# A change to a kernel

A Trainium2 kernel in raw Bass. Each change is traced through the code before it is run; then its result is given, and at the end why.

## The inputs

The reference program's inputs, by name, type and shape:

~~~text
L0_attn_x: float32 [16, 512, 256]
L0_attn_Wr: float32 [256, 256]
L0_attn_Wk: float32 [256, 256]
L0_attn_Wv: float32 [256, 256]
L0_attn_Wo: float32 [256, 256]
L0_attn_W1: float32 [1024, 256]
L0_attn_b1: float32 [1024]
L0_attn_W2: float32 [256, 1024]
L0_attn_b2: float32 [256]
L0_attn_ln1_g: float32 [256]
L0_attn_ln1_b: float32 [256]
L0_attn_ln2_g: float32 [256]
L0_attn_ln2_b: float32 [256]
L0_ffn_We: float32 [8, 256, 256]
L0_ffn_be: float32 [8, 256]
L0_ffn_Wg: float32 [256, 8]
L0_ffn_bg: float32 [8]
~~~

## The kernel

This version passes the check below. Parts that the changes do not touch are left out, as marked.

~~~python
from contextlib import ExitStack
import concourse.bass as bass
from concourse import mybir
F32 = mybir.dt.float32
F32R = mybir.dt.float32r
U32 = mybir.dt.uint32
ALU = mybir.AluOpType
ACT = mybir.ActivationFunctionType
P = 128
B, T, D, F, E = 16, 512, 256, 1024, 8
STEPS = 16
N = STEPS * B
CHUNKS = T // STEPS
TILES = N // P
DK = D // P
FK = F // P
RKV_TILES = 3 * DK
EPS = 1e-5
THRESHOLD = 2.0
DECAY = 0.9
COL_H1 = RKV_TILES * B
COL_H2 = COL_H1 + FK * B
COLS = COL_H2 + DK * B
LAG_X = -2
LAG_RKV = -1
LAG_Y = 1
LAG_S = 3
LAG_Z = 5
LAG_M = 6
LAG_F = 7
LIF_BEATS = CHUNKS + 4
FIRST_STEADY = LAG_F
UNROLL = 4
STEADY_TURNS = (CHUNKS - 1 + LAG_RKV + 1 - FIRST_STEADY) // UNROLL
FIRST_DRAIN = FIRST_STEADY + UNROLL * STEADY_TURNS
LAST_FULL = CHUNKS - 1 + LAG_Y
LAST_BEAT = CHUNKS - 1 + LAG_F
C_B1, C_B2, C_G1, C_BE1 = 0, FK, FK + DK, FK + 2 * DK
C_BG = C_BE1 + DK
C_IOTA = C_BG + TILES * E
C_ID = C_IOTA + E
C_G2 = C_ID + P
C_BE2 = C_G2 + D
C_BEXP = C_BE2 + D
C_ALL = C_BEXP + D
PIECE = DK * D
PIECE0 = DK * (D + E)
W1_PIECES = DK * F // PIECE
W2_PIECES = FK * D // PIECE
PIECES = W1_PIECES + W2_PIECES + E
RAW_SLOTS = 4
ROW_HH, ROW_LH, ROW_HL = 0, 32, 64
STACK = ROW_HL + E
STEADY = dict(y=(0, 1, 2, 3, 4), z_sum=5, spikes_h1=7, fin_sum=5,
              gate=(6, 7, 8, 9, 12, 13, 14, 14, 15, 16, 18, 20), add_e0=(18, 22),
              ln1_sum=7, ln1_stats=(8, 9), ln1_aggr=10, ln1_norm=13,
              ln2_stats=(11, 12), ln2_aggr=13, ln2_scale=(16, 17), ln2_add=19,
              ln3_stats=20, ln3_aggr=21, ln3_shift=24, x3_low=30,
              fin_stats=25, fin_aggr=26, fin_shift=28)
FILL = dict(z_sum=-1, y=(-1,) * 5, spikes_h1=-1, fin_sum=-1,
            gate=(4, 5, 6, 7, 9, 10, 10, 11, 12, 13, 17, 18), add_e0=(14, 15),
            ln1_sum=2, ln1_stats=(3, 4), ln1_aggr=5, ln1_norm=9,
            ln2_stats=(0, 1), ln2_aggr=2, ln2_scale=(6, 7), ln2_add=8,
            ln3_stats=9, ln3_aggr=10, ln3_shift=16, x3_low=31,
            fin_stats=25, fin_aggr=26, fin_shift=31)
DRAIN = dict(z_sum=-1, y=(-1,) * 5, spikes_h1=-1, fin_sum=-1,
             gate=(-1, 0, 1, 2, 3, 4, 5, 6, 6, 7, 12, 13), add_e0=(11, 12),
             ln1_sum=-1, ln1_stats=(-1, -1), ln1_aggr=-1, ln1_norm=4,
             ln2_stats=(0, 1), ln2_aggr=2, ln2_scale=(2, 5), ln2_add=8,
             ln3_stats=9, ln3_aggr=10, ln3_shift=14, x3_low=26,
             fin_stats=16, fin_aggr=17, fin_shift=22)
class Beat:
    def __init__(self, k, turn=None):
        self.k, self.turn = k, turn
    @property
    def edge(self):
        return self.turn is None and (self.k < FIRST_STEADY or self.k > LAST_FULL)
    def edges_before(self):
        return self.k if self.k < FIRST_STEADY else FIRST_STEADY + self.k - LAST_FULL - 1
    @property
    def dve_spikes(self):
        return FK if self.edge else 0
    def value(self, per, lag, add=0):
        n = per * (self.k - lag) + add
        return n if self.turn is None else self.turn * (UNROLL * per) + n
    def has(self, lag):
        return self.turn is not None or 0 <= self.k - lag < CHUNKS + (lag == LAG_X)
    def lif(self):
        return self.turn is not None or 0 <= self.k < LIF_BEATS
    def chunk(self, lag):
        return self.value(1, lag)
    def slot(self, lag, slots):
        return (self.k - lag) % slots
    def fills(self, add=0):
        if self.turn is not None:
            return self.turn * (UNROLL * 8) + 8 * self.k - 4 + add
        done = lambda lag: min(max(self.k - lag, 0), CHUNKS)
        return 3 * done(LAG_RKV) + 4 * done(LAG_Y) + done(LAG_S) + add
    def w2_fills(self):
        return self.fills(-4 if self.turn is not None or Beat(self.k - 1).has(LAG_Y) else 0)
    def loads(self, lag, slots):
        n = 16 * ((self.k - lag) // slots + 1)
        return n if self.turn is None else self.turn * (16 * UNROLL // slots) + n
def some(n):
    return not isinstance(n, int) or n > 0
def build(nc, x_T, x_tok, w_rkv, w_o, w_1, w_2, w_e0, w_e, consts, out):
    with ExitStack() as ctx:
        def sb(name, shape, dt=F32):
            return ctx.enter_context(nc.sbuf_tensor(name, shape, dt))
        def sem(name):
            return ctx.enter_context(nc.semaphore(name))
        wrkv_raw = sb("wrkv_raw", [P, 3, DK * D])
        wrkv_hi, wrkv_lo = sb("wrkv_hi", [P, 3, DK * D], F32R), sb("wrkv_lo", [P, 3, DK * D], F32R)
        wo = sb("wo", [P, DK, D])
        w1_hi, w1_lo = sb("w1_hi", [P, DK * F], F32R), sb("w1_lo", [P, DK * F], F32R)
        w2_hi, w2_lo = sb("w2_hi", [P, FK * D], F32R), sb("w2_lo", [P, FK * D], F32R)
        we0_hi, we0_lo = sb("we0_hi", [P, PIECE0], F32R), sb("we0_lo", [P, PIECE0], F32R)
        we_hi, we_lo = sb("we_hi", [P, E - 1, PIECE], F32R), sb("we_lo", [P, E - 1, PIECE], F32R)
        cst = sb("cst", [P, C_ALL])
        ident = cst[:, C_ID:C_ID + P]
        ln2_gain = cst[:, C_G2:C_G2 + D]
        ln2_bias = cst[:, C_BE2:C_BE2 + D]
        bias_raw = cst[0:STACK, C_BEXP:C_BEXP + D]
        bias_stack = sb("bias_stack", [STACK, D], F32R)
        decay = sb("decay", [P, DK * B, STEPS])
        neg_half = sb("neg_half", [P, TILES])
        U = sb("U", [P, 2, STEPS, COLS])
        V = sb("V", [P, COLS])
# ... lines 129 to 141 left out
        w = sb("w", [P, TILES, D])
        x3 = sb("x3", [P, TILES, D])
        x3_hi, x3_lo = sb("x3_hi", [P, 2, DK, N], F32R), sb("x3_lo", [P, 2, DK, N], F32R)
        term = sb("term", [P, RAW_SLOTS, PIECE0])
        psum_terms = sb("psum_terms", [P, TILES, D])
# ... lines 147 to 163 left out
        ps_proj = ctx.enter_context(nc.psum_tensor("ps_proj", [P, 2, 2, N], F32))
        ps_attn = ctx.enter_context(nc.psum_tensor("ps_attn", [P, 2, 256], F32))
        ps_zx = ctx.enter_context(nc.psum_tensor("ps_zx", [P, 2, 256], F32))
        ps_e0 = ctx.enter_context(nc.psum_tensor("ps_e0", [P, TILES, 512], F32))
        ps_e = ctx.enter_context(nc.psum_tensor("ps_e", [P, 2, TILES, D], F32))
        consts_loaded = sem("consts_loaded")
        wrkv_loaded = [sem(f"wrkv_loaded{f}") for f in range(3)]
        wrkv_hi_ready, wrkv_lo_ready = sem("wrkv_hi_ready"), sem("wrkv_lo_ready")
        x_hi_ready, x_lo_ready = sem("x_hi_ready"), sem("x_lo_ready")
        bias_hi_ready, bias_lo_ready = sem("bias_hi_ready"), sem("bias_lo_ready")
        wo_loaded = sem("wo_loaded")
        raw_loaded = [sem(f"raw_loaded{i}") for i in range(RAW_SLOTS)]
# ... lines 176 to 178 left out
        out_stored = sem("out_stored")
        vec_set, pool_set = sem("vec_set"), sem("pool_set")
        proj_filled, proj_read = sem("proj_filled"), sem("proj_read")
        lif, lif_half = sem("lif"), sem("lif_half")
# ... lines 183 to 187 left out
        ln2_steps, ln3_steps = sem("ln2_steps"), sem("ln3_steps")
        x3T_done, x3_hi_ready, x3_lo_ready = sem("x3T_done"), sem("x3_hi_ready"), sem("x3_lo_ready")
        rstd_ready = [sem(f"rstd_ready{i}") for i in range(4)]
        e0_done, expert_done = sem("e0_done"), sem("expert_done")
        gate_steps, gexp_ready = sem("gate_steps"), sem("gexp_ready")
        gateT_done, gateT_ready, bias_done = sem("gateT_done"), sem("gateT_ready"), sem("bias_done")
        e0_added, term_ready, sum_steps = sem("e0_added"), sem("term_ready"), sem("sum_steps")
        fin_steps, x3_ready, res_ready = sem("fin_steps"), sem("x3_ready"), sem("res_ready")
        dve_waited, pool_waited = sem("dve_waited"), sem("pool_waited")
        Y_STEPS, LN1_STEPS, LN2_STEPS, LN3_STEPS, GATE_STEPS, FIN_STEPS, SUM_STEPS = 7, 7, 8, 5, 17, 6, 7
        GATES_DONE = 15
        def pieces_of(p):
            if p < W1_PIECES:
                s = slice(p * PIECE, (p + 1) * PIECE)
                return w_1[:, s], w1_hi[:, s], w1_lo[:, s], PIECE
            p -= W1_PIECES
            if p < W2_PIECES:
                s = slice(p * PIECE, (p + 1) * PIECE)
                return w_2[:, s], w2_hi[:, s], w2_lo[:, s], PIECE
            p -= W2_PIECES
            if p == 0:
                return w_e0, we0_hi[:, :], we0_lo[:, :], PIECE0
            return w_e[p - 1], we_hi[:, p - 1, :], we_lo[:, p - 1, :], PIECE
        def pieces_in(k):
            per = {-1: range(0, 4), 0: range(4, 8), 1: range(8, 11), 2: range(11, 14), 3: range(14, 16)}
            return per.get(k, range(0))
        def run_beats(eng, beat):
            for k in range(LAG_X, FIRST_STEADY):
                beat(Beat(k))
            with eng.Fori(0, STEADY_TURNS) as turn:
                for u in range(UNROLL):
                    beat(Beat(FIRST_STEADY + u, turn))
            for k in range(FIRST_DRAIN, LAST_BEAT + 1):
                beat(Beat(k))
        block = ctx.enter_context(nc.Block())
        @block.sync
        def _(sp):
            def load_xt(b):
                if some(b.value(1, LAG_X + 1)):
                    sp.wait_ge(x_lo_ready, b.value(1, LAG_X + 1))
                s = b.slot(LAG_X, 2)
                sp.dma_start(xt[:, s], x_T[b.chunk(LAG_X)]).then_inc(xt_loaded[s], 16)
            def beat(b):
                if b.has(LAG_X):
                    load_xt(b)
                if b.turn is None and b.k == LAG_X:
                    for f in range(3):
                        sp.dma_start(wrkv_raw[:, f, :], w_rkv[f]).then_inc(wrkv_loaded[f], 16)
                    sp.dma_start(cst[:], consts).then_inc(consts_loaded, 16)
                    sp.dma_start(wo[:], w_o).then_inc(wo_loaded, 16)
                if b.turn is None:
                    for p in pieces_in(b.k):
                        src, _, _, n = pieces_of(p)
                        if some(p - RAW_SLOTS + 1):
                            sp.wait_ge(split_lo, p - RAW_SLOTS + 1)
                        sp.dma_start(term[:, p % RAW_SLOTS, 0:n], src).then_inc(raw_loaded[p % RAW_SLOTS], 16)
                if b.has(LAG_Y - 1):
                    if some(b.value(LN1_STEPS, LAG_Y, 1)):
                        sp.wait_ge(ln1_steps, b.value(LN1_STEPS, LAG_Y, 1))
                    sp.dma_start(xa[:], x_tok[b.chunk(LAG_Y - 1)]).then_inc(xa_loaded, 16)
                if b.has(LAG_Z - 1):
                    if some(b.value(LN2_STEPS, LAG_Z, LN2_STEPS)):
                        sp.wait_ge(ln2_steps, b.value(LN2_STEPS, LAG_Z, LN2_STEPS))
                    sp.dma_start(xb[:], x_tok[b.chunk(LAG_Z - 1)]).then_inc(xb_loaded, 16)
            run_beats(sp, beat)
        @block.tensor
        def _(pe):
            def split_product(dst, parts, k0=True, last_k=True):
                mm, n = None, 3 * len(parts)
                i = 0
                for a_hi, a_lo, b_hi, b_lo in parts:
                    for lhs, rhs in ((a_hi, b_hi), (a_lo, b_hi), (a_hi, b_lo)):
                        mm = pe.matmul(dst, lhs, rhs, start=(i == 0), stop=(i == n - 1))
                        i += 1
                return mm
            def proj_bank(b, fill):
                if some(b.fills(fill - 1)):
                    pe.wait_ge(proj_read, b.fills(fill - 1))
                base = b.fills() if b.turn is None else 0
                return (base + fill) % 2
            def rkv(b, f):
                if f == 0:
                    pe.wait_ge(x_lo_ready, b.value(1, LAG_RKV, 1))
                if b.turn is None and b.k == LAG_RKV:
                    pe.wait_ge(wrkv_lo_ready, f + 1)
                bank = proj_bank(b, f)
                for e in range(2):
                    def cols(k):
                        c = k * D + e * P
                        return slice(c, c + P)
                    mm = split_product(ps_proj[:, bank, e, :],
                                       [(wrkv_hi[:, f, cols(k)], wrkv_lo[:, f, cols(k)], x_hi[:, k, :], x_lo[:, k, :])
                                        for k in range(DK)])
                mm.then_inc(proj_filled, 1)
            def attn(b):
                pe.wait_ge(y_steps, b.value(Y_STEPS, LAG_Y, Y_STEPS))
                if some(b.value(DK, LAG_Y)):
                    pe.wait_ge(x1_ready, b.value(DK, LAG_Y))
                if some(b.value(1, LAG_M)):
                    pe.wait_ge(gateT_ready, b.value(1, LAG_M))
                for j in range(TILES):
                    for k in range(DK):
                        mm = pe.matmul(ps_attn[:, j, :], y[:, k * N + j * P:k * N + (j + 1) * P],
                                       wo[:, k, :], start=(k == 0), stop=(k == DK - 1))
                mm.then_inc(attn_done, 1)
            def transpose4(dst, src_tile, done):
                for i in range(2):
                    for j in range(2):
                        mm = pe.transpose(dst[:, i, j * P:(j + 1) * P], src_tile(i, j), ident)
                mm.then_inc(done, 1)
            def w2(b, fill):
                bank = proj_bank(b, fill)
                pe.wait_ge(s1_ready, b.value(FK, LAG_S, FK))
                for e in range(DK):
                    for ft in range(FK):
                        for part, wp in enumerate((w2_hi, w2_lo)):
                            c = ft * D + e * P
                            mm = pe.matmul(ps_proj[:, bank, e, :], wp[:, c:c + P], s1[:, ft, :],
                                           start=(ft == 0 and part == 0), stop=(ft == FK - 1 and part == 1))
                mm.then_inc(proj_filled, 1)
            def w1(b, fill0):
                for f in range(4):
                    bank = proj_bank(b, fill0 + f)
                    def cols(k, e):
                        c = k * F + (2 * f + e) * P
                        return slice(c, c + P)
                    for e in range(2):
                        for k in range(DK):
                            if f == 0 and e == 0:
                                pe.wait_ge(x1_hi_ready, b.value(DK, LAG_Y, k + 1))
                            for wp in (w1_hi, w1_lo):
                                pe.matmul(ps_proj[:, bank, e, :], wp[:, cols(k, e)], x1_hi[:, k, :],
                                          start=(k == 0 and wp is w1_hi), stop=False)
                        for k in range(DK):
                            if f == 0 and e == 0:
                                pe.wait_ge(x1_lo_ready, b.value(DK, LAG_Y, k + 1))
                            mm = pe.matmul(ps_proj[:, bank, e, :], w1_hi[:, cols(k, e)], x1_lo[:, k, :],
                                           start=False, stop=(k == DK - 1))
                    mm.then_inc(proj_filled, 1)
            def x3_tile(b, lag, k, j):
                s = b.slot(lag, 2)
                return x3_hi[:, s, k, j * P:(j + 1) * P], x3_lo[:, s, k, j * P:(j + 1) * P]
            def expert0(b):
                pe.wait_ge(x3_lo_ready, b.value(1, LAG_M, 1))
                if some(b.value(2, LAG_M)):
                    pe.wait_ge(e0_added, b.value(2, LAG_M))
                for j in range(TILES):
                    mm = split_product(ps_e0[:, j, 0:D + E],
                                       [(*x3_tile(b, LAG_M, k, j), we0_hi[:, k * (D + E):(k + 1) * (D + E)],
                                         we0_lo[:, k * (D + E):(k + 1) * (D + E)]) for k in range(DK)])
                mm.then_inc(e0_done, 1)
            def expert(b, e):
                if some(b.value(E - 1, LAG_M, e - 2)):
                    pe.wait_ge(term_ready, b.value(E - 1, LAG_M, e - 2))
                bank = (b.slot(LAG_M, 2) * (E - 1) + e - 1) % 2
                for j in range(TILES):
                    mm = split_product(ps_e[:, bank, j, :],
                                       [(*x3_tile(b, LAG_M, k, j), we_hi[:, e - 1, k * D:(k + 1) * D],
                                         we_lo[:, e - 1, k * D:(k + 1) * D]) for k in range(DK)])
                mm.then_inc(expert_done, 1)
            def gates_T(b):
                pe.wait_ge(gate_steps, b.value(GATE_STEPS, LAG_M, GATE_STEPS))
                for j in range(TILES):
                    mm = pe.transpose(ps_attn[0:STACK, j, 0:P], gate_parts[:, j, :].bitcast(F32), ident)
                mm.then_inc(gateT_done, 1)
            def biases(b):
                pe.wait_ge(gateT_ready, b.value(1, LAG_M, 1))
                if b.has(LAG_Z):
                    pe.wait_ge(x3_lo_ready, b.value(1, LAG_Z, 1))
                if b.turn is None and b.k == LAG_M:
                    pe.wait_ge(bias_lo_ready, 1)
                for j in range(TILES):
                    mm = pe.matmul(ps_zx[:, j, :], gate_T[:, j, :], bias_stack[:], start=True, stop=True)
                mm.then_inc(bias_done, 1)
            def z_T(b):
                pe.wait_ge(z_ready, b.value(2, LAG_Z, 2))
                if b.has(LAG_F):
                    pe.wait_ge(fin_steps, b.value(FIN_STEPS, LAG_F, 1))
                transpose4(ps_zx, lambda j, k: z[:, k, j * P:(j + 1) * P], zT_done)
            def beat(b):
                edge = b.edge
                if b.has(LAG_Z) and edge and b.k < FIRST_STEADY:
                    z_T(b)
                if b.has(LAG_M) and b.k > LAG_M:
                    expert0(b)
                if b.has(LAG_Z) and edge and b.k > FIRST_STEADY:
                    z_T(b)
                if b.has(LAG_RKV) and not edge:
                    rkv(b, 0)
                if b.has(LAG_Y):
                    if b.turn is None and b.k == LAG_Y:
                        pe.wait_ge(wo_loaded, 16)
                        pe.wait_ge(consts_loaded, 16)
                    attn(b)
                if b.has(LAG_Z) and not edge:
                    z_T(b)
                if b.has(LAG_M) and b.k == LAG_M:
                    pe.wait_ge(split_lo, PIECES)
                    expert0(b)
                fill = 0
                if b.has(LAG_RKV):
                    for f in range(3):
                        if f or edge:
                            rkv(b, f)
                    fill += 3
                if b.has(LAG_S):
                    if b.turn is None and b.k == LAG_S:
                        pe.wait_ge(split_lo, W1_PIECES + W2_PIECES)
                    w2(b, fill)
                    fill += 1
                if b.has(LAG_Y):
                    pe.wait_ge(ln1_steps, b.value(LN1_STEPS, LAG_Y, LN1_STEPS))
                    transpose4(ps_attn, lambda k, j: x1n[:, j, k * P:(k + 1) * P], x1T_done)
                if b.has(LAG_M):
                    for e in (1, 2, 3):
                        expert(b, e)
                if b.has(LAG_Y):
                    if b.turn is None and b.k == LAG_Y:
                        pe.wait_ge(split_lo, W1_PIECES)
                    w1(b, fill)
                if b.has(LAG_M):
                    expert(b, 4)
                if b.has(LAG_Z):
                    pe.wait_ge(x3_ready, b.value(1, LAG_Z, 1))
                    transpose4(ps_zx, lambda k, j: x3[:, j, k * P:(k + 1) * P], x3T_done)
                if b.has(LAG_M):
                    gates_T(b)
                    for e in (5, 6, 7):
                        expert(b, e)
                    biases(b)
            run_beats(pe, beat)
        @block.scalar
        def _(act):
            def copy(out_, in_):
                return nc.scalar.activation(out_, in_, ACT.Identity)
            def to_lif(b, fill, col, tiles, bias):
                base = b.fills() if b.turn is None else 0
                bank = (base + fill) % 2
                dst = U[:, (b.k + 1) % 2, :, :]
                act.wait_ge(proj_filled, b.fills(fill + 1))
                if bias is None:
                    v = dst[:, :, col:col + tiles * B].rearrange("p t (g b) -> p g t b", b=B)
                    copy(v, ps_proj[:, bank, 0:tiles, :].rearrange("p g (t b) -> p g t b", b=B)).then_inc(proj_read, 1)
                    return
                for e in range(tiles):
                    last = nc.scalar.activation(dst[:, :, col + e * B:col + (e + 1) * B],
                                                ps_proj[:, bank, e, :].rearrange("p (t b) -> p t b", b=B),
                                                ACT.Identity, bias=cst[:, bias + e:bias + e + 1])
                last.then_inc(proj_read, 1)
            def read_x1(b):
                slot = b.slot(LAG_Y, 4)
                act.wait_ge(x1T_done, b.value(1, LAG_Y, 1))
                if some(b.value(2, LAG_Y + 4, 2)):
                    act.wait_ge(z_ready, b.value(2, LAG_Y + 4, 2))
                if some(b.fills()):
                    act.wait_ge(proj_filled, b.fills())
                for k in range(DK):
                    if k == 1 and b.has(LAG_M):
                        read_expert(b, 1)
                    for dst, done in ((x1_hi[:], x1_hi_ready), (x1[:, slot], x1_ready)):
                        nc.scalar.activation(dst[:, k, :], ps_attn[:, k, :], ACT.Identity,
                                             bias=cst[:, C_BE1 + k:C_BE1 + k + 1],
                                             scale=cst[:, C_G1 + k:C_G1 + k + 1]).then_inc(done, 1)
            def read_expert(b, e):
                slot = (e - 1) % RAW_SLOTS
                act.wait_ge(expert_done, b.value(E - 1, LAG_M, e))
                if e < RAW_SLOTS:
                    if some(b.value(SUM_STEPS, LAG_F, 1)):
                        act.wait_ge(sum_steps, b.value(SUM_STEPS, LAG_F, e + RAW_SLOTS - 1))
                elif e > RAW_SLOTS:
                    act.wait_ge(sum_steps, b.value(SUM_STEPS, LAG_M, max(e - RAW_SLOTS - 1, 1)))
                if e == 1:
                    act.wait_ge(gate_steps, b.value(GATE_STEPS, LAG_M, GATES_DONE))
                bank = (b.slot(LAG_M, 2) * (E - 1) + e - 1) % 2
                for j in range(TILES):
                    last = nc.scalar.activation(term[:, slot, j * D:(j + 1) * D], ps_e[:, bank, j, :],
                                                ACT.Identity, scale=gate[:, b.slot(LAG_M, 2), j, e:e + 1])
                last.then_inc(term_ready, 1)
            def split_x(b):
                act.wait_ge(xt_loaded[b.slot(LAG_X, 2)], b.loads(LAG_X, 2))
                if b.has(LAG_RKV):
                    act.wait_ge(proj_filled, b.fills(3))
                copy(x_hi[:], xt[:, b.slot(LAG_X, 2)]).then_inc(x_hi_ready, 1)
            def normalised(ln, dst, src):
                for j in range(TILES):
                    last = nc.scalar.activation(dst[:, j, :], src[:, j, :], ACT.Identity,
                                                bias=shift[ln][:, j:j + 1], scale=rstd[ln][:, j:j + 1])
                return last
            def norm_x3(b):
                act.wait_ge(ln3_steps, b.value(LN3_STEPS, LAG_Z, LN3_STEPS))
                if b.has(LAG_M):
                    act.wait_ge(e0_added, b.value(2, LAG_M, 2))
                if some(b.value(1, LAG_Z)):
                    act.wait_ge(x3T_done, b.value(1, LAG_Z))
                normalised(2, x3, w).then_inc(x3_ready, 1)
            def beat(b):
                if b.turn is None and b.k == LAG_M:
                    act.wait_ge(split_lo, PIECES)
                fill = 0
                if b.has(LAG_RKV):
                    if b.has(LAG_Y):
                        act.wait_ge(y_steps, b.value(Y_STEPS, LAG_Y, Y_STEPS))
                    for f in range(3):
                        to_lif(b, f, 2 * f * B, 2, None)
                    fill += 3
                if b.has(LAG_M):
                    act.wait_ge(gate_steps, b.value(GATE_STEPS, LAG_M, 7))
                    nc.scalar.activation(gexp[:], gdiff[:], ACT.Exp).then_inc(gexp_ready, 1)
                if b.has(LAG_S):
                    if b.has(LAG_Z):
                        act.wait_ge(z_ready, b.value(2, LAG_Z, 2))
                    to_lif(b, fill, COL_H2, 2, C_B2)
                    fill += 1
                if b.has(LAG_Y):
                    read_x1(b)
                elif b.has(LAG_M):
                    read_expert(b, 1)
                if b.has(LAG_M):
                    read_expert(b, 2)
                if b.has(LAG_Y):
                    if b.has(LAG_S):
                        act.wait_ge(s1_ready, b.value(FK, LAG_S, FK))
                    for f in (0, 1):
                        to_lif(b, fill + f, COL_H1 + 2 * f * B, 2, C_B1 + 2 * f)
                if b.has(LAG_M):
                    read_expert(b, 3)
                if b.has(LAG_Y):
                    to_lif(b, fill + 2, COL_H1 + 4 * B, 2, C_B1 + 4)
                if b.has(LAG_Z):
                    norm_x3(b)
                if b.has(LAG_Y):
                    to_lif(b, fill + 3, COL_H1 + 6 * B, 2, C_B1 + 6)
                if b.has(LAG_M):
                    read_expert(b, 4)
                if b.turn is None and b.k == LAG_RKV:
                    act.wait_ge(consts_loaded, 16)
                    copy(bias_stack[:], bias_raw).then_inc(bias_hi_ready, 1)
                    act.wait_ge(vec_set, 5)
                if b.has(LAG_Z):
                    act.wait_ge(x3T_done, b.value(1, LAG_Z, 1))
                    if some(b.value(E - 1, LAG_Z + 2, E - 1)):
                        act.wait_ge(expert_done, b.value(E - 1, LAG_Z + 2, E - 1))
                    copy(x3_hi[:, b.slot(LAG_Z, 2)], ps_zx[:]).then_inc(x3_hi_ready, 1)
                if b.has(LAG_M):
                    act.wait_ge(gateT_done, b.value(1, LAG_M, 1))
                    if some(b.value(1, LAG_M)):
                        act.wait_ge(bias_done, b.value(1, LAG_M))
                    copy(gate_T[:], ps_attn[0:STACK, :, 0:P]).then_inc(gateT_ready, 1)
                if b.has(LAG_X):
                    split_x(b)
                if b.turn is None and b.k == LAG_X:
                    for f in range(3):
                        act.wait_ge(wrkv_loaded[f], 16)
                        copy(wrkv_hi[:, f, :], wrkv_raw[:, f, :]).then_inc(wrkv_hi_ready, 1)
                if b.has(LAG_M):
                    for e in (5, 6, 7):
                        read_expert(b, e)
                if b.has(LAG_F):
                    act.wait_ge(fin_steps, b.value(FIN_STEPS, LAG_F, FIN_STEPS))
                    normalised(3, res, res).then_inc(res_ready, 1)
                    act.wait_ge(res_ready, b.value(1, LAG_F, 1))
                    act.dma_start(out[b.chunk(LAG_F)], res[:]).then_inc(out_stored, 16)
                if b.turn is None:
                    for p in pieces_in(b.k):
                        _, hi, _, n = pieces_of(p)
                        act.wait_ge(raw_loaded[p % RAW_SLOTS], 16 * (p // RAW_SLOTS + 1))
                        copy(hi, term[:, p % RAW_SLOTS, 0:n]).then_inc(split_hi, 1)
            run_beats(act, beat)
            act.wait_ge(out_stored, 16 * CHUNKS)
        @block.vector
        def _(dve):
            v = nc.vector
            def spikes_view(slot, tile, tiles):
                return U[:, slot, :, tile * B:(tile + tiles) * B]
            def lif_part(b, c0, c1, first_half):
                s = b.k % 2
                done = lif_half if first_half else lif
                before = 2 * STEPS * b.edges_before() if first_half else b.value(2 * STEPS, 0)
                def membrane(t):
                    if some(before + 2 * t):
                        dve.wait_ge(done, before + 2 * t)
                    v.scalar_tensor_tensor(out=U[:, s, t, c0:c1], in0=V[:, c0:c1], scalar=0.5,
                                           in1=U[:, s, t, c0:c1], op0=ALU.mult, op1=ALU.add).then_inc(done, 1)
                def reset(t):
                    dve.wait_ge(done, before + 2 * t + 1)
                    u = U[:, s, t, c0:c1]
                    v.scalar_tensor_tensor(out=V[:, c0:c1], in0=u, scalar=THRESHOLD, in1=u,
                                           op0=ALU.is_lt, op1=ALU.mult).then_inc(done, 1)
                return membrane, reset
            def after(sem_, per, lag, b, n):
                dve.wait_ge(sem_, b.value(per, lag, n))
            def plain(b):
                if b.turn is not None:
                    dve.sem_inc(dve_waited, 1)
            def z_sum(b, k):
                if k == 0:
                    if some(b.value(1, LAG_Z)):
                        dve.wait_ge(zT_done, b.value(1, LAG_Z))
                    dve.wait_ge(x1_ready, b.value(DK, LAG_Z, DK))
                s2 = U[:, (b.k - 1) % 2, :, COL_H2 + k * B:COL_H2 + (k + 1) * B]
                v.scalar_tensor_tensor(out=z[:, k, :].rearrange("p (t b) -> p t b", b=B), in0=s2,
                                       scalar=THRESHOLD,
                                       in1=x1[:, b.slot(LAG_Z, 4), k, :].rearrange("p (t b) -> p t b", b=B),
                                       op0=ALU.is_ge, op1=ALU.add).then_inc(z_ready, 1)
            def y_stage(b, step):
                slot = (b.k - 1) % 2
                chain = lambda n: after(y_steps, Y_STEPS, LAG_Y, b, n)
                if step == 0:
                    if some(b.value(1, LAG_Y)):
# ... lines 597 to 621 left out
            def bn_stats(ln, j, src, steps):
                v.bn_stats(stats[ln][:, j, :], src).then_inc(steps, 1)
            def bn_aggr(b, ln, steps, per, lag, done):
                after(steps, per, lag, b, done)
                plain(b)
                for j in range(TILES):
                    v.bn_aggr(mv[ln][:, j, :], stats[ln][:, j, :]).then_inc(steps, 1)
            def normalise(b, ln, dst, src, steps, lag):
                dve.wait_ge(rstd_ready[ln], b.value(2, lag, 2))
                for j in range(TILES):
                    v.tensor_scalar(dst[:, j, :], src[:, j, :], mv[ln][:, j, 0:1], rstd[ln][:, j:j + 1],
                                    ALU.subtract, ALU.mult).then_inc(steps, 1)
            def mean_shift(b, ln, steps, lag):
                dve.wait_ge(rstd_ready[ln], b.value(2, lag, 2))
                v.scalar_tensor_tensor(out=shift[ln][:], in0=mv[ln][:, :, 0], scalar=-1.0, in1=rstd[ln][:],
                                       op0=ALU.mult, op1=ALU.mult).then_inc(steps, 1)
            def ln1_sum(b):
                dve.wait_ge(attn_done, b.value(1, LAG_Y, 1))
                dve.wait_ge(xa_loaded, b.value(16, LAG_Y, 16))
                if some(b.value(1, LAG_Y)):
                    dve.wait_ge(x1T_done, b.value(1, LAG_Y))
                v.tensor_tensor(x1n[:], xa[:], ps_attn[:], ALU.add).then_inc(ln1_steps, 1)
            def ln2_scale(b, j):
                if j == 0 and some(b.value(1, LAG_Z)):
                    dve.wait_ge(x3_ready, b.value(1, LAG_Z))
                v.scalar_tensor_tensor(out=w[:, j, :], in0=ps_zx[:, j, :], scalar=mv[1][:, j, 0:1],
                                       in1=ln2_gain, op0=ALU.subtract, op1=ALU.mult).then_inc(ln2_steps, 1)
            def ln2_add(b, j):
                v.scalar_tensor_tensor(out=w[:, j, :], in0=w[:, j, :], scalar=rstd[1][:, j:j + 1],
                                       in1=xb[:, j, :], op0=ALU.mult, op1=ALU.add).then_inc(ln2_steps, 1)
            def x3_low(b):
                dve.wait_ge(x3_hi_ready, b.value(1, LAG_Z, 1))
                s = b.slot(LAG_Z, 2)
                if some(b.value(E - 1, LAG_Z + 2, E - 1)):
                    dve.wait_ge(expert_done, b.value(E - 1, LAG_Z + 2, E - 1))
                v.tensor_tensor(x3_lo[:, s], ps_zx[:], x3_hi[:, s].bitcast(F32),
                                ALU.subtract).then_inc(x3_lo_ready, 1)
            def gate_stage(b, step):
                gslot = b.slot(LAG_M, 2)
                chain = lambda n: after(gate_steps, GATE_STEPS, LAG_M, b, n)
                if step == 0:
                    dve.wait_ge(e0_done, b.value(1, LAG_M, 1))
# ... lines 664 to 716 left out
            def add_e0(b, j):
                if j == 0:
                    dve.wait_ge(gate_steps, b.value(GATE_STEPS, LAG_M, GATES_DONE))
                    if some(b.value(SUM_STEPS, LAG_M + 1)):
                        dve.wait_ge(sum_steps, b.value(SUM_STEPS, LAG_M + 1))
                v.scalar_tensor_tensor(out=acc[:, b.slot(LAG_M, 2), j, :], in0=ps_e0[:, j, 0:D],
                                       scalar=gate[:, b.slot(LAG_M, 2), j, 0:1], in1=x3[:, j, :],
                                       op0=ALU.mult, op1=ALU.add).then_inc(e0_added, 1)
            def fin_stage(b, step):
                chain = lambda n: after(fin_steps, FIN_STEPS, LAG_F, b, n)
                if step == 0:
                    dve.wait_ge(bias_done, b.value(1, LAG_F, 1))
                    dve.wait_ge(e0_added, b.value(2, LAG_F, 2))
                    v.tensor_tensor(acc[:, b.slot(LAG_F, 2)], acc[:, b.slot(LAG_F, 2)], ps_zx[:], ALU.add).then_inc(fin_steps, 1)
                if step == 1:
                    dve.wait_ge(sum_steps, b.value(SUM_STEPS, LAG_F, SUM_STEPS))
# ... lines 733 to 738 left out
            def side(b, slot):
                at = STEADY if not b.edge else FILL if b.k < FIRST_STEADY else DRAIN
                if b.has(LAG_Z):
                    if slot == at["z_sum"]:
                        z_sum(b, 0)
                        z_sum(b, 1)
                if b.has(LAG_Y):
                    for step in range(5):
                        if slot == at["y"][step]:
                            y_stage(b, step)
                if b.has(LAG_S) and b.dve_spikes and slot == at["spikes_h1"]:
                    spikes_h1(b)
                if b.has(LAG_F) and slot == at["fin_sum"]:
                    fin_stage(b, 0)
                if b.has(LAG_Z):
                    for j in range(TILES):
                        if slot == at["ln2_stats"][j]:
                            if j == 0:
                                dve.wait_ge(zT_done, b.value(1, LAG_Z, 1))
                            bn_stats(1, j, ps_zx[:, j, :], ln2_steps)
                    if slot == at["ln2_aggr"]:
                        bn_aggr(b, 1, ln2_steps, LN2_STEPS, LAG_Z, 2)
# ... lines 761 to 776 left out
                if b.has(LAG_Z):
# ... lines 778 to 782 left out
                    if slot == at["ln2_add"]:
# ... lines 784 to 787 left out
                        ln2_add(b, 1)
                    if slot == at["ln3_stats"]:
                        after(ln2_steps, LN2_STEPS, LAG_Z, b, 8)
                        bn_stats(2, 0, w[:, 0, :], ln3_steps)
                        bn_stats(2, 1, w[:, 1, :], ln3_steps)
                    if slot == at["ln3_aggr"]:
                        bn_aggr(b, 2, ln3_steps, LN3_STEPS, LAG_Z, 2)
                if b.has(LAG_M):
                    for j in range(TILES):
                        if slot == at["add_e0"][j]:
                            add_e0(b, j)
                if b.has(LAG_Z) and slot == at["ln3_shift"]:
                    mean_shift(b, 2, ln3_steps, LAG_Z)
                if b.has(LAG_F):
                    if slot == at["fin_stats"]:
                        fin_stage(b, 1)
                    if slot == at["fin_aggr"]:
                        fin_stage(b, 2)
                if b.has(LAG_Z) and slot == at["x3_low"]:
                    x3_low(b)
                if b.has(LAG_F) and slot == at["fin_shift"]:
                    fin_stage(b, 3)
            def lif_columns(b):
                if b.turn is not None:
                    return 0, COLS
                has = [0 <= b.k - lag < CHUNKS for lag in (0, 2, 4)]
                edges = [0, COL_H1, COL_H2, COLS]
                return edges[has.index(True)], edges[3 - has[::-1].index(True)]
            def spikes_h1(b):
                if some(b.w2_fills()):
                    dve.wait_ge(proj_filled, b.w2_fills())
                for ft in range(FK - b.dve_spikes, FK):
                    v.tensor_scalar(s1[:, ft, :].rearrange("p (t b) -> p t b", b=B),
                                    U[:, (b.k - 1) % 2, :, COL_H1 + ft * B:COL_H1 + (ft + 1) * B],
                                    THRESHOLD, None, ALU.is_ge).then_inc(s1_ready, 1)
            def beat(b):
                if 0 < b.k <= LIF_BEATS:
                    dve.wait_ge(lif, b.value(2 * STEPS, 0))
                side(b, -1)
                if b.lif():
                    c0, c1 = lif_columns(b)
                    if some(b.fills()):
                        dve.wait_ge(proj_read, b.fills())
                    mid = (c0 + c1) // 2 if b.edge else c0
                    membrane, reset = lif_part(b, mid, c1, False)
                    if b.edge:
                        membrane_half, reset_half = lif_part(b, c0, mid, True)
                    for t in range(STEPS):
                        if b.edge:
                            membrane_half(t)
                        membrane(t)
                        side(b, 2 * t)
                        if b.edge:
                            reset_half(t)
                        reset(t)
                        side(b, 2 * t + 1)
                else:
                    for slot in range(2 * STEPS):
                        side(b, slot)
            v.memset(V[:], 0.0).then_inc(vec_set, 1)
            v.memset(h_last[:], 0.0).then_inc(vec_set, 1)
            v.memset(decay[:], DECAY).then_inc(vec_set, 1)
            v.memset(gate_parts[:].bitcast(F32), 0.0).then_inc(vec_set, 1)
            dve.wait_ge(vec_set, 4)
            v.memset(decay[:, :, 0], 0.0).then_inc(vec_set, 1)
            for f in range(3):
                dve.wait_ge(wrkv_hi_ready, f + 1)
                v.tensor_tensor(wrkv_lo[:, f, :], wrkv_raw[:, f, :], wrkv_hi[:, f, :].bitcast(F32),
                                ALU.subtract).then_inc(wrkv_lo_ready, 1)
            dve.wait_ge(vec_set, 5)
            dve.wait_ge(bias_hi_ready, 1)
            rows = slice(ROW_HL, STACK)
            v.tensor_tensor(bias_stack[rows, :], bias_raw[rows, :], bias_stack[rows, :].bitcast(F32),
                            ALU.subtract).then_inc(bias_lo_ready, 1)
            run_beats(dve, beat)
        @block.gpsimd
        def _(pool):
            g = nc.gpsimd
            def plain(b):
                if b.turn is not None:
                    pool.sem_inc(pool_waited, 1)
            def reciprocal_std(b, ln, steps, per, lag, done):
                pool.wait_ge(steps, b.value(per, lag, done))
                plain(b)
                g.tensor_scalar(veps[ln][:], mv[ln][:, :, 1], EPS, None, ALU.add).then_inc(rstd_ready[ln], 1)
                pool.wait_ge(rstd_ready[ln], b.value(2, lag, 1))
                g.tensor_tensor(rstd[ln][:], veps[ln][:], neg_half[:], ALU.pow).then_inc(rstd_ready[ln], 1)
# ... lines 875 to 887 left out
            def split_x(b):
                pool.wait_ge(x_hi_ready, b.value(1, LAG_X, 1))
                g.tensor_tensor(x_lo[:], xt[:, b.slot(LAG_X, 2)], x_hi[:].bitcast(F32),
                                ALU.subtract).then_inc(x_lo_ready, 1)
            def add_term(b, lag, e):
                pool.wait_ge(term_ready, b.value(E - 1, lag, e))
                if e == 2:
                    if some(b.value(SUM_STEPS, lag)):
                        pool.wait_ge(sum_steps, b.value(SUM_STEPS, lag))
                    first = term[:, 0, 0:PIECE]
                else:
                    pool.wait_ge(sum_steps, b.value(SUM_STEPS, lag, e - 2))
                    first = psum_terms[:].rearrange("p j d -> p (j d)")
                g.tensor_tensor(psum_terms[:].rearrange("p j d -> p (j d)"), first,
                                term[:, (e - 1) % RAW_SLOTS, 0:PIECE], ALU.add).then_inc(sum_steps, 1)
            def add_all(b):
                pool.wait_ge(sum_steps, b.value(SUM_STEPS, LAG_F, SUM_STEPS - 1))
                pool.wait_ge(fin_steps, b.value(FIN_STEPS, LAG_F, 1))
                if some(b.value(16, LAG_F)):
                    pool.wait_ge(out_stored, b.value(16, LAG_F))
                g.tensor_tensor(res[:], acc[:, b.slot(LAG_F, 2)], psum_terms[:], ALU.add).then_inc(sum_steps, 1)
            def add_bias(b):
                if b.turn is None:
                    pool.wait_ge(consts_loaded, 16)
                pool.wait_ge(xb_loaded, b.value(16, LAG_Z, 16))
                for j in range(TILES):
                    last = g.tensor_tensor(xb[:, j, :], xb[:, j, :], ln2_bias, ALU.add)
                last.then_inc(xb_ready, 1)
            def split_x1(b):
                for k in range(DK):
                    pool.wait_ge(x1_ready, b.value(DK, LAG_Y, k + 1))
                    g.tensor_tensor(x1_lo[:, k, :], x1[:, b.slot(LAG_Y, 4), k, :], x1_hi[:, k, :].bitcast(F32),
                                    ALU.subtract).then_inc(x1_lo_ready, 1)
            def beat(b):
                has_y, has_z, has_m, has_f = (b.has(lag) for lag in (LAG_Y, LAG_Z, LAG_M, LAG_F))
                if b.has(LAG_S):
                    for part in range((FK - b.dve_spikes) // 2):
                        spikes_h1(b, part)
                if b.edge:
                    if has_z:
                        add_bias(b)
                    if has_f:
                        for e in (4, 5, 6, 7):
                            add_term(b, LAG_F, e)
                else:
                    add_bias(b)
                    add_term(b, LAG_F, 4)
                if has_y:
                    reciprocal_std(b, 0, ln1_steps, LN1_STEPS, LAG_Y, 5)
                if has_z:
                    reciprocal_std(b, 1, ln2_steps, LN2_STEPS, LAG_Z, 4)
                if b.edge:
                    if has_y:
                        split_x1(b)
                    if has_f:
                        add_all(b)
                else:
                    add_term(b, LAG_F, 5)
                    add_term(b, LAG_F, 6)
                    split_x1(b)
                    add_term(b, LAG_F, 7)
                    add_all(b)
                if has_z:
                    reciprocal_std(b, 2, ln3_steps, LN3_STEPS, LAG_Z, 4)
                if not b.edge:
                    add_term(b, LAG_M, 2)
                if has_f:
                    reciprocal_std(b, 3, fin_steps, FIN_STEPS, LAG_F, 5)
                if has_m:
                    if b.edge:
                        add_term(b, LAG_M, 2)
                    add_term(b, LAG_M, 3)
                if b.has(LAG_X):
                    split_x(b)
                if b.turn is None:
                    for p in pieces_in(b.k):
                        _, hi, lo, n = pieces_of(p)
                        pool.wait_ge(split_hi, p + 1)
                        g.tensor_tensor(lo, term[:, p % RAW_SLOTS, 0:n], hi.bitcast(F32),
                                        ALU.subtract).then_inc(split_lo, 1)
# ... lines 968 to 970 left out
def kernel(**inputs):
# ... lines 972 to 976 left out
    by_time = x.transpose(1, 0, 2).reshape(CHUNKS, N, D)
    col = lambda v, n: v.reshape(n, P).T
    wide = lambda v: np.broadcast_to(v.reshape(1, -1), (P, v.size))
    k_first = lambda m: m.reshape(m.shape[0] // P, P, m.shape[1]).transpose(1, 0, 2)
    we = a["L0_ffn_We"]
    bias_rows = np.zeros((P, D), np.float32)
# ... lines 983 to 987 left out
        wide(np.arange(E, dtype=np.float32)), np.eye(P, dtype=np.float32),
# ... lines 989 to 1003 left out
    for name in arrays:
        arrays[name] = np.ascontiguousarray(arrays[name])
        args.append(nc.dram_tensor(name, arrays[name].shape, F32, kind="ExternalInput").ap())
    out = nc.dram_tensor("out", (CHUNKS, P, TILES, D), F32, kind="ExternalOutput").ap()
# ... lines 1008 to 1012 left out
~~~

## The check

Each version is built for the chip and then run in the instruction-level simulator with its race detector on. The run must end, and the outputs must be finite and agree with the reference within bounds. A version can fail by a data race, a semaphore race, a deadlock, NaN or inf, wrong values, a read of memory that it has not written, or a refusal by the build. The simulator fills memory that was never written with NaN and refuses most reads of bytes that still belong to an earlier tile.

## Change 1, to the kernel above

~~~diff
--- before.py
+++ after.py
@@ -61,7 +61,7 @@
             gate=(4, 5, 6, 7, 9, 10, 10, 11, 12, 13, 17, 18), add_e0=(14, 15),
             ln1_sum=2, ln1_stats=(3, 4), ln1_aggr=5, ln1_norm=9,
             ln2_stats=(0, 1), ln2_aggr=2, ln2_scale=(6, 7), ln2_add=8,
-            ln3_stats=9, ln3_aggr=10, ln3_shift=16, x3_low=31,
+            ln3_stats=9, ln3_aggr=10, ln3_shift=14, x3_low=27,
             fin_stats=25, fin_aggr=26, fin_shift=31)
 DRAIN = dict(z_sum=-1, y=(-1,) * 5, spikes_h1=-1, fin_sum=-1,
              gate=(-1, 0, 1, 2, 3, 4, 5, 6, 6, 7, 12, 13), add_e0=(11, 12),
@@ -305,8 +305,8 @@
                             mm = pe.matmul(ps_proj[:, bank, e, :], wp[:, c:c + P], s1[:, ft, :],
                                            start=(ft == 0 and part == 0), stop=(ft == FK - 1 and part == 1))
                 mm.then_inc(proj_filled, 1)
-            def w1(b, fill0):
-                for f in range(4):
+            def w1(b, fill0, banks):
+                for f in banks:
                     bank = proj_bank(b, fill0 + f)
                     def cols(k, e):
                         c = k * F + (2 * f + e) * P
@@ -359,6 +359,9 @@
                 for j in range(TILES):
                     mm = pe.matmul(ps_zx[:, j, :], gate_T[:, j, :], bias_stack[:], start=True, stop=True)
                 mm.then_inc(bias_done, 1)
+            def x3_T(b):
+                pe.wait_ge(x3_ready, b.value(1, LAG_Z, 1))
+                transpose4(ps_zx, lambda k, j: x3[:, j, k * P:(k + 1) * P], x3T_done)
             def z_T(b):
                 pe.wait_ge(z_ready, b.value(2, LAG_Z, 2))
                 if b.has(LAG_F):
@@ -404,12 +407,14 @@
                 if b.has(LAG_Y):
                     if b.turn is None and b.k == LAG_Y:
                         pe.wait_ge(split_lo, W1_PIECES)
-                    w1(b, fill)
+                    w1(b, fill, (0, 1))
+                    if b.has(LAG_Z) and edge:
+                        x3_T(b)
+                    w1(b, fill, (2, 3))
                 if b.has(LAG_M):
                     expert(b, 4)
-                if b.has(LAG_Z):
-                    pe.wait_ge(x3_ready, b.value(1, LAG_Z, 1))
-                    transpose4(ps_zx, lambda k, j: x3[:, j, k * P:(k + 1) * P], x3T_done)
+                if b.has(LAG_Z) and not (b.has(LAG_Y) and edge):
+                    x3_T(b)
                 if b.has(LAG_M):
                     gates_T(b)
                     for e in (5, 6, 7):
@@ -480,6 +485,11 @@
                 if some(b.value(1, LAG_Z)):
                     act.wait_ge(x3T_done, b.value(1, LAG_Z))
                 normalised(2, x3, w).then_inc(x3_ready, 1)
+            def read_x3_hi(b):
+                act.wait_ge(x3T_done, b.value(1, LAG_Z, 1))
+                if some(b.value(E - 1, LAG_Z + 2, E - 1)):
+                    act.wait_ge(expert_done, b.value(E - 1, LAG_Z + 2, E - 1))
+                copy(x3_hi[:, b.slot(LAG_Z, 2)], ps_zx[:]).then_inc(x3_hi_ready, 1)
             def beat(b):
                 if b.turn is None and b.k == LAG_M:
                     act.wait_ge(split_lo, PIECES)
@@ -511,23 +521,19 @@
                         to_lif(b, fill + f, COL_H1 + 2 * f * B, 2, C_B1 + 2 * f)
                 if b.has(LAG_M):
                     read_expert(b, 3)
+                if b.has(LAG_Z) and b.has(LAG_Y) and b.edge:
+                    norm_x3(b)
+                    read_x3_hi(b)
                 if b.has(LAG_Y):
                     to_lif(b, fill + 2, COL_H1 + 4 * B, 2, C_B1 + 4)
-                if b.has(LAG_Z):
+                if b.has(LAG_Z) and not (b.has(LAG_Y) and b.edge):
                     norm_x3(b)
                 if b.has(LAG_Y):
                     to_lif(b, fill + 3, COL_H1 + 6 * B, 2, C_B1 + 6)
                 if b.has(LAG_M):
                     read_expert(b, 4)
-                if b.turn is None and b.k == LAG_RKV:
-                    act.wait_ge(consts_loaded, 16)
-                    copy(bias_stack[:], bias_raw).then_inc(bias_hi_ready, 1)
-                    act.wait_ge(vec_set, 5)
-                if b.has(LAG_Z):
-                    act.wait_ge(x3T_done, b.value(1, LAG_Z, 1))
-                    if some(b.value(E - 1, LAG_Z + 2, E - 1)):
-                        act.wait_ge(expert_done, b.value(E - 1, LAG_Z + 2, E - 1))
-                    copy(x3_hi[:, b.slot(LAG_Z, 2)], ps_zx[:]).then_inc(x3_hi_ready, 1)
+                if b.has(LAG_Z) and not (b.has(LAG_Y) and b.edge):
+                    read_x3_hi(b)
                 if b.has(LAG_M):
                     act.wait_ge(gateT_done, b.value(1, LAG_M, 1))
                     if some(b.value(1, LAG_M)):
~~~

### Trace

1. Hunks in order.
 - `FILL`: `ln3_shift` 16 to 14, `x3_low` 31 to 27 (DVE slots; `ln3_steps`, `x3_lo_ready`, `x3_lo`).
 - PE `w1`: takes `banks`, looping over them instead of `range(4)` (`ps_proj`, `proj_filled`).
 - PE `x3_T(b)`: new helper with the `x3_ready` wait and four transposes into `ps_zx`, incrementing `x3T_done`.
 - PE `beat`: `w1` in halves, `x3_T` between them on an edge beat with Y and Z, otherwise in the old place.
 - ACT `read_x3_hi(b)`: new helper, the body of the former inline block (`x3T_done`, `expert_done`, `x3_hi`, `x3_hi_ready`).
 - ACT `beat`: `norm_x3` and `read_x3_hi` moved ahead of `to_lif(b, fill + 2, ...)` on edge beats with Y and Z. A four-line block under `b.k == LAG_RKV` is deleted: the `consts_loaded` wait, `copy(bias_stack[:], bias_raw).then_inc(bias_hi_ready, 1)` and `act.wait_ge(vec_set, 5)`.

2. Which beats take the new path? CHUNKS = 512/16 = 32. STEADY_TURNS = (32-1-1+1-7)//4 = 6, FIRST_DRAIN = 7+24 = 31, LAST_FULL = 32, LAST_BEAT = 38. `edge` holds for k < 7 or k > 32 outside the loop. `has(LAG_Y)` needs 0 <= k-1 < 32 and `has(LAG_Z)` needs 0 <= k-5 < 32. An edge beat with both is k = 5 or 6 only. Beats 7 to 32 and 33 to 36 keep the old order.

3. Does the split `w1` keep its bank and counter arithmetic? `proj_bank(b, fill0 + f)` still gets f = 0,1 and then 2,3, with the same `fill` argument. At k = 5, `fill` is 3+1 = 4, so fills 4,5 come before the transposes and 6,7 after. The guards `if f == 0 and e == 0` fire once, in the first call. Eight fills per beat remain, so `proj_filled` reaches the same counts.

4. Can PE and ACT block each other at beat 5? PE issues `w1` f = 0,1, then waits on `x3_ready` >= `b.value(1, 5, 1)` = 1. ACT calls `to_lif` for `fill + 0` and `fill + 1`, already filled, then `norm_x3`. That waits on `ln3_steps` >= 5. `has(LAG_M)` is false, as 5-6 < 0, and the `x3T_done` lower bound is 0. Then `x3_ready` becomes 1, PE transposes, `x3T_done` becomes 1, ACT copies `x3_hi`, and both go on to f = 2,3. The DVE slot loop waits for `proj_read` only up to `b.fills()`, the fills of earlier beats, so it does not depend on f = 2,3. No cycle arises from this move.

5. Beat 6: `norm_x3` waits on `ln3_steps` >= 10 and `e0_added` >= 2. DVE issues `ln3_shift` at slot 14 and `add_e0` at 14 and 15. `add_e0` needs `gate_steps` >= 15, and the gate's exponential is issued by ACT early in the beat, before `norm_x3`. Some of `gate_stage` and `side` is left out. The printed waits give no cycle: `x3_low` at slot 27 waits on `x3_hi_ready`, which now needs no later DVE work.

6. Is `ps_zx` safe when the transposes come earlier? The DVE reads in `ln2_scale` come before `ln2_add`, then `ln3_stats`, which waits `after(ln2_steps, ..., 8)`. `norm_x3` waits on all five `ln3_steps`, and PE waits on `x3_ready`. The chain is DVE read, `ln3_steps`, ACT, `x3_ready`, PE write. The ACT read follows `x3T_done`, and the DVE `x3_low` read follows `x3_hi_ready`. ACT and DVE reads of one bank are thus serialised, which matters because the Trainium skill on PSUM says even read against read of one bank and quadrant raises a collision. `biases` then waits on `x3_lo_ready` before writing the bank. Closed.

7. Now the deleted block. Does any added line copy `bias_raw` into `bias_stack` or increment `bias_hi_ready`? The added lines in ACT `beat` are the `norm_x3`/`read_x3_hi` calls and their conditions. `read_x3_hi` increments only `x3_hi_ready`. The block is not moved; it is gone.

8. Who depends on it? The DVE prologue, before `run_beats(dve, beat)`, has
 `dve.wait_ge(vec_set, 5)`
 `dve.wait_ge(bias_hi_ready, 1)`.
 The first is met by the five memsets on DVE itself. The second needs one increment of `bias_hi_ready`. The only printed `.then_inc(bias_hi_ready, 1)` was the deleted copy. The semaphore stays at 0. Parts left out cannot be inspected, but the diff changes none of them, and the printed consumer needs exactly the single increment that was removed.

9. Follow the stall. DVE finishes its memsets and the three `wrkv_lo` subtractions, so `wrkv_lo_ready` reaches 3, and stops at the `bias_hi_ready` wait. It never enters beat -2 or any later one. PE runs `rkv` for beats -1 and 0, with ACT emptying the banks in `to_lif` into U slots 0 and 1. At k = 1, PE `attn` waits on `y_steps` >= 7 and ACT's beat waits on `y_steps` >= 7 before its first `to_lif`. `y_stage` runs on DVE only, so neither returns. Pool at k = 1 has Y and waits in `reciprocal_std` for `ln1_steps` >= 5, also from DVE. SP waits at k = 1 for `ln1_steps`. Every engine ends waiting on DVE.

10. Could another fault come before the stall? The unwritten `bias_stack` is read by the DVE subtraction and by `biases` on PE, but the first sits behind the blocked wait and the second behind `bias_lo_ready`. So NaN or an unwritten read is not reached. The loss of ACT's `vec_set` wait touches no memory that ACT uses in printed beats -1 and 0. ACT's third U write, at k = 1, would reuse slot 0 but is behind `y_steps`. No unordered pair appears in those early beats.

11. Weighing. The reordering of `x3_T`, `norm_x3` and `read_x3_hi` holds together on beats 5 and 6. The lost `bias_stack` copy is met first and on every schedule: DVE waits for ever on `bias_hi_ready` and the run cannot end. A hang is forecast.

Verdict before the run: it deadlocks (chance of passing: 2 in 100).

### Result

The version deadlocked.

~~~text
DeadlockException: Deadlock detected!
simulate(): machine quiescent with 45 timeline(s) still parked — deadlock:
  core 0 I-330: parked on SemWait { wait: SyncWait { sync_type: semaphore, id: 128, ant_name: Some("y_steps"), wait_mode: sem_ge_imm, wait_value: Some(7), wait_reg: None }, receive_overhead_ns: 29 }
  core 0 I-3680: parked on SemWait { wait: SyncWait { sync_type: semaphore, id: 128, ant_name: Some("y_steps"), wait_mode: sem_ge_imm, wait_value: Some(7), wait_reg: None }, receive_overhead_ns: 4 }
  core 0 I-4882: parked on SemWait { wait: SyncWait { sync_type: semaphore, id: 108, ant_name: Some("bias_hi_ready"), wait_mode: sem_ge_imm, wait_value: Some(1), wait_reg: None }, receive_overhead_ns: 7 }
[cut]
~~~

## Trying a fix

Step 8 found it: I-4882 is parked on `bias_hi_ready` >= 1, whose copy was deleted. As in step 9, I-330 and I-3680 wait for `y_steps` >= 7. The message is cut there. The block must return at its old place.

~~~diff
--- before.py
+++ after.py
@@ -533,4 +533,8 @@
                 if b.has(LAG_M):
                     read_expert(b, 4)
+                if b.turn is None and b.k == LAG_RKV:
+                    act.wait_ge(consts_loaded, 16)
+                    copy(bias_stack[:], bias_raw).then_inc(bias_hi_ready, 1)
+                    act.wait_ge(vec_set, 5)
                 if b.has(LAG_Z) and not (b.has(LAG_Y) and b.edge):
                     read_x3_hi(b)
~~~

At beat -1 ACT again writes `bias_stack` and raises `bias_hi_ready` to 1, so DVE passes its prologue and enters the beats. The `vec_set` wait needs only the five memsets and adds no cycle. The remaining risk is the reordering on beats 5 and 6, hidden until now by the stall; its printed waits close in the trace, though parts of `side` and `gate_stage` are left out. A pass is likely. Chance of passing: 91 in 100.

The patched version passed the check.

The pass confirms that the lost block was the only fault the check could find; the patched version was not run on a chip. The patch cures it: the four lines return at their old place, and the copy writes `bias_stack` as well as raising the count. It gives up nothing of the change, whose reordering on beats 5 and 6 stays. The two `FILL` slot moves were not tested alone.

## Why change 1 failed

The rule comes from the code: a `wait_ge` never ends if the increments that can still run do not bring the semaphore to its count. Before the change, ACT's copy at `b.k == LAG_RKV` raised `bias_hi_ready` once, which is all that the DVE prologue asks for. The same copy wrote the `bias_stack` rows that the DVE subtraction reads and replaces (`ROW_HL` to `STACK`), and the rows below them that `biases` reads as copied.

A chip would hang too (not run): the Trainium skill on debugging hangs lists unsatisfiable semaphore waits as a cause of kernel hangs.

The trace in hindsight. The forecast was right. Steps 7 and 8 decided it. Recounted, 32 chunks, 6 turns, first drain beat 31, last full beat 32, last beat 38 and the new path on beats 5 and 6 only all hold.

The patched version keeps the reordering, so its result supports steps 4 to 6 in the simulator; it does not settle the chip. Step 5 rested partly on left-out lines of `gate_stage` and `side`, and step 8 noted unseen parts; the message settles the latter doubt.

To carry over. When a change moves an inline block into a helper, compare the deleted lines with the added ones, and for each `then_inc` that has vanished look for the waits that still need it, including those in another engine's prologue.
